# A change to a kernel

A Trainium2 kernel in Tile for eight cores. Each change is traced through the code before it is run; then its result is given, and at the end why.

## The inputs

From the reference program:

~~~python
kernel_name = 'mk_xattn_ffn_d1_seqx_r8_7ddd89'
~~~

The reference program's inputs, by name, type and shape, before any split over the cores:

~~~text
x: bfloat16 [64, 64, 256]
ctx_1024: bfloat16 [64, 64, 128]
L0_xattn_Wq: bfloat16 [256, 256]
L0_xattn_bq: bfloat16 [256]
L0_xattn_Wk: bfloat16 [128, 256]
L0_xattn_bk: bfloat16 [256]
L0_xattn_Wv: bfloat16 [128, 256]
L0_xattn_bv: bfloat16 [256]
L0_xattn_Wkv_dca: bfloat16 [128, 512]
L0_xattn_bkv_dca: bfloat16 [512]
L0_xattn_qn_w: bfloat16 [16]
L0_xattn_qn_b: bfloat16 [16]
L0_xattn_kn_w: bfloat16 [16]
L0_xattn_kn_b: bfloat16 [16]
L0_xattn_kn_dca_w: bfloat16 [16]
L0_xattn_kn_dca_b: bfloat16 [16]
L0_xattn_Wo: bfloat16 [256, 256]
L0_xattn_bo: bfloat16 [256]
L0_ffn_router_weight: bfloat16 [16, 256]
L0_ffn_e_bias: bfloat16 [16]
L0_ffn_w_up: bfloat16 [16, 256, 128]
L0_ffn_w_down: bfloat16 [16, 128, 256]
L0_ffn_shared_up: bfloat16 [256, 512]
L0_ffn_shared_down: bfloat16 [512, 256]
~~~

## The kernel

This version passes the check below.

~~~python
import numpy as np
import ml_dtypes
from concourse import bass, mybir
from concourse.libnrt import (
    PhysicalAddress,
    get_dma_mask_from_physical,
    logical_to_physical_core_id,
)
BF = mybir.dt.bfloat16
F32 = mybir.dt.float32
U32 = mybir.dt.uint32
ALU = mybir.AluOpType
ACT = mybir.ActivationFunctionType
AX = mybir.AxisListType.X
def input_shard_spec():
    ax = ("core_a", "core_b", "hbm")
    return {"x": (ax, None, None), "ctx_1024": (ax, None, None)}
def _consts():
    p = np.arange(128)
    ident = np.eye(128, dtype=np.float32)
    gsel = np.zeros((128, 4, 32), np.float32)
    for c in range(2):
        for h in range(8):
            gsel[16 * h:16 * h + 16, c, 8 * c + h] = 1 / 16
            gsel[16 * h:16 * h + 16, 2 + c, 16 + 8 * c + h] = 1 / 16
    dsel = np.zeros((128, 2, 32), np.float32)
    rsel = np.zeros((128, 2, 128), np.float32)
    for j in range(32):
        g, cc, eo = (j >> 2) & 1, (j >> 1) & 1, j & 1
        for key in range(64):
            if (key >= 48) == bool(g):
                dsel[64 * eo + key, cc, j] = 1
                if j < 8:
                    rsel[j::32, cc, 64 * eo + key] = 1
    e = np.zeros((32, 2, 2, 128), np.float32)
    for c in range(2):
        for h in range(8):
            e[8 * c + h, 0, c, 16 * h:16 * h + 16] = 1
            e[16 + 8 * c + h, 1, c, 16 * h:16 * h + 16] = 0.25
    msk = np.zeros((128, 2, 256), np.float32)
    n = np.arange(256) % 64
    msk[0, 1] = n < 48
    msk[1, 1] = n >= 48
    msk[2, 0] = 1
    ca = np.concatenate([a.reshape(128, -1) for a in (ident, gsel, dsel, rsel, msk)], 1)
    ones = np.ones((32, 128), np.float32)
    cb = np.concatenate([a.reshape(32, -1) for a in (e, ones)], 1)
    iota = np.broadcast_to(np.arange(16, dtype=np.float32), (128, 16))
    lt = np.zeros((4, 4), np.float32)
    for g in range(4):
        for j in range(g):
            lt[g, j] = 1
    em = np.stack([(p % 32 < 16), (p % 32 >= 16)], 1).astype(np.float32)
    cf = np.concatenate([iota, np.broadcast_to(lt.reshape(1, 16), (128, 16)), em], 1)
    bf = ml_dtypes.bfloat16
    return ca.astype(bf), cb.astype(bf), np.ascontiguousarray(cf, np.float32)
def kernel(tc, ins, outs):
    from contextlib import ExitStack
    with ExitStack() as es:
        _body(tc, ins, outs, es)
def _body(tc, ins, outs, es):
    nc = tc.nc
    V, S, G, T, D = nc.vector, nc.scalar, nc.gpsimd, nc.tensor, nc.sync
    ap = lambda t: t[tuple(slice(None) for _ in t.shape)]
    A = lambda n: ap(ins["L0_xattn_" + n])
    Fw = lambda n: ap(ins["L0_ffn_" + n])
    ca_np, cb_np, cf_np = _consts()
    ca_d = nc.inline_tensor(ca_np, name="ca_c")
    cb_d = nc.inline_tensor(cb_np, name="cb_c")
    cf_d = nc.inline_tensor(cf_np, name="cf_c")
    cp = es.enter_context(tc.sbuf_pool(name="const", bufs=1))
    wp = es.enter_context(tc.sbuf_pool(name="work", bufs=2))
    ps = es.enter_context(tc.psum_pool(name="ps", bufs=1))
    def mm(out, lhsT, rhs, start=True, stop=True):
        T.matmul(out, lhsT, rhs, start=start, stop=stop, skip_group_check=True)
    S.preload_act_table_set("natural_log_exp_and_others")
    junk = cp.tile([128, 512], BF, name="junk")
    V.memset(junk[:], 0.0)
    xt = cp.tile([128, 4, 256], BF, name="xt")
    ct = cp.tile([128, 4, 128], BF, name="ct")
    ca = cp.tile([128, ca_np.shape[1]], BF, name="ca")
    cb = cp.tile([32, cb_np.shape[1]], BF, name="cb")
    cf = cp.tile([128, cf_np.shape[1]], F32, name="cf")
    wq = cp.tile([128, 2, 256], BF, name="wq")
    wk = cp.tile([128, 2, 256], BF, name="wk")
    wd = cp.tile([128, 512], BF, name="wd")
    wo = cp.tile([128, 2, 256], BF, name="wo")
    R = cp.tile([3, 2, 256], BF, name="R")
    nw = cp.tile([32, 3, 16], BF, name="nw")
    qb = cp.tile([128, 1], BF, name="qb")
    eb = cp.tile([128, 16], BF, name="eb")
    bo = cp.tile([1, 256], BF, name="bo")
    rw = cp.tile([16, 256], BF, name="rw")
    wup = cp.tile([128, 16, 2, 128], BF, name="wup")
    wdn = cp.tile([128, 16, 256], BF, name="wdn")
    shu = cp.tile([128, 2, 512], BF, name="shu")
    shd = cp.tile([128, 4, 256], BF, name="shd")
    xf = ap(ins["x"]).rearrange("b t d -> (b t) d").rearrange("(t p) d -> p t d", p=128)
    cxf = ap(ins["ctx_1024"]).rearrange("b t d -> (b t) d").rearrange("(t p) d -> p t d", p=128)
    row = lambda ap: ap.rearrange("(o n) -> o n", o=1)
    rr = cp.tile([1, 512], BF, name="rr")
    G.memset(R[:], 0.0)
    D.dma_start(out=xt[:, 0:2], in_=xf[:, 0:2])
    S.dma_start(out=wq[:], in_=A("Wq").rearrange("(c p) n -> p c n", p=128))
    D.dma_start(out=ca[:], in_=ca_d[:, :])
    S.dma_start(out=ct[:], in_=cxf)
    D.dma_start(out=xt[:, 2:4], in_=xf[:, 2:4])
    S.dma_start(out=wk[:, 0], in_=A("Wk"))
    D.dma_start(out=wk[:, 1], in_=A("Wv"))
    S.dma_start(out=wd[:], in_=A("Wkv_dca"))
    D.dma_start(out=R[2:3, 0], in_=row(A("bq")))
    for i, nm in enumerate(("bk", "bv")):
        D.dma_start(out=rr[:, 256 * i:256 * i + 256], in_=row(A(nm)))
    D.dma_start(out=R[1:2], in_=A("bkv_dca").rearrange("(o t n) -> o t n", o=1, t=2))
    D.dma_start(out=cb[:], in_=cb_d[:, :])
    for i, nm in enumerate(("qn_w", "kn_w", "kn_dca_w")):
        D.dma_start(out=nw[:, i], in_=A(nm).partition_broadcast(32))
    D.dma_start(out=qb[:], in_=row(A("qn_b")).rearrange("o (n i) -> o n i", i=1).broadcast_to([8, 16, 1]))
    D.dma_start(out=rw[:], in_=Fw("router_weight"))
    D.dma_start(out=wo[:], in_=A("Wo").rearrange("(c p) n -> p c n", p=128))
    D.dma_start(out=bo[:], in_=row(A("bo")))
    D.dma_start(out=cf[:], in_=cf_d[:, :])
    D.dma_start(out=eb[:], in_=Fw("e_bias").partition_broadcast(128))
    D.dma_start(out=shu[:], in_=Fw("shared_up").rearrange("(p c) n -> p c n", c=2))
    D.dma_start(out=shd[:], in_=Fw("shared_down").rearrange("(k p) n -> p k n", p=128))
    for i in range(2):
        s8 = slice(8 * i, 8 * i + 8)
        D.dma_start(out=wup[:, s8], in_=Fw("w_up")[s8].rearrange("e (p c) n -> p e c n", c=2))
        D.dma_start(out=wdn[:, s8], in_=Fw("w_down")[s8].rearrange("e p n -> p e n"))
    ident = ca[:, 0:128]
    gsel = ca[:, 128:256].rearrange("p (k n) -> p k n", n=32)
    dsel = ca[:, 256:320].rearrange("p (k n) -> p k n", n=32)
    rsel = ca[:, 320:576].rearrange("p (k n) -> p k n", n=128)
    ebase = cb[:, 0:512].rearrange("p (q c n) -> p q c n", q=2, c=2)
    msk = ca[:, 576:1088].rearrange("p (q n) -> p q n", q=2)
    ones = cb[0:32, 512:640]
    iota = cf[:, 0:16]
    ltm = cf[:, 16:32].rearrange("p (a b) -> p a b", a=4)
    em = cf[:, 32:34]
    eps5 = cp.tile([128, 1], F32, name="eps5")
    eps6 = cp.tile([128, 1], F32, name="eps6")
    V.memset(eps5[:], 1e-5)
    V.memset(eps6[:], 1e-6)
    vbd = [cp.tile([128, 4, 8, 2, 16], BF, name=f"vbd{h}") for h in range(2)]
    mx = [cp.tile([128, 2, 4, 32], BF, name=f"mx{h}") for h in range(2)]
    ctm = cp.tile([128, 8, 2, 64], BF, name="ctm")
    ctd = cp.tile([128, 8, 2, 64], BF, name="ctd")
    for t in [ctm, ctd] + vbd + mx:
        G.memset(t[:], 0.0)
    recv = cp.tile([128, 2, 8, 512], BF, name="recv")
    G.memset(recv[:], 0.0)
    osb = [cp.tile([128, 512], BF, name=f"osb{h}") for h in range(2)]
    def warm(h, n):
        t = ps.tile([128, 512], F32, name="wm", tag=f"mm{h}", bufs=2)
        for _ in range(n):
            mm(t[:], junk[:, 0:128], junk[:])
    def ln_stats(src, nm):
        st = wp.tile([128, 2, 6], F32, name="st" + nm)
        mv = wp.tile([128, 2, 2], F32, name="mv" + nm)
        for t in range(2):
            V.bn_stats(out=st[:, t], in_=src[:, t])
            V.bn_aggr(out=mv[:, t], in_=st[:, t])
        rs = wp.tile([128, 2], F32, name="rs" + nm)
        S.activation(rs[:], mv[:, :, 1], ACT.Ln, bias=eps5[:])
        S.activation(rs[:], rs[:], ACT.Exp, scale=-0.5)
        return mv, rs
    def ln1(h):
        x2 = xt[:, 2 * h:2 * h + 2]
        mv, rs = ln_stats(x2, "1")
        xh = wp.tile([128, 2, 256], BF, name="xh")
        for t in range(2):
            V.tensor_scalar(xh[:, t], x2[:, t], mv[:, t, 0:1], rs[:, t:t + 1], ALU.subtract, ALU.mult)
        return xh
    xhs = [ln1(0)]
    wqc = cp.tile([128, 2, 256], BF, name="wqc")
    wkc = cp.tile([128, 256], BF, name="wkc")
    wdc = cp.tile([128, 256], BF, name="wdc")
    bc = cp.tile([128, 256], BF, name="bc")
    V.memset(bc[:], 0.0)
    wkv = wk[:].rearrange("p a (h t d) -> p (a h) t d", t=2, d=16)
    def centre(dst, src, parts, n, nm):
        sm = cp.tile([parts, n], F32, name="sm" + nm)
        V.tensor_reduce(out=sm[:], in_=src, axis=AX, op=ALU.add)
        V.scalar_tensor_tensor(out=dst, in0=sm[:].unsqueeze(2).broadcast_to([parts, n, 16]),
                               scalar=-1.0 / 16, in1=src, op0=ALU.mult, op1=ALU.add)
    g16 = lambda ap: ap.rearrange("p (h d) -> p h d", d=16)
    for c in range(2):
        centre(g16(wqc[:, c]), g16(wq[:, c]), 128, 16, f"q{c}")
    centre(g16(wkc[:]), wkv[:, :, 0], 128, 16, "k")
    centre(g16(wdc[:]), g16(wd[:, 0:256]), 128, 16, "d")
    V.tensor_copy(out=R[0:1].rearrange("o t (h d) -> o t h d", d=16),
                  in_=rr[:].rearrange("o (h t d) -> o t h d", t=2, d=16))
    centre(g16(bc[0:3]), g16(R[:, 0]), 3, 16, "b")
    ew = cp.tile([32, 3, 2, 128], BF, name="ew")
    for i, qk in enumerate((0, 1, 1)):
        V.tensor_tensor(out=ew[:, i].rearrange("p c (h d) -> p (c h) d", d=16),
                        in0=ebase[:, qk].rearrange("p c (h d) -> p (c h) d", d=16),
                        in1=nw[:, i].unsqueeze(1).broadcast_to([32, 16, 16]), op=ALU.mult)
    qbf = cp.tile([128, 1], F32, name="qbf")
    V.tensor_copy(out=qbf[:], in_=qb[:])
    identf = cp.tile([128, 128], F32, name="identf")
    V.tensor_copy(out=identf[:], in_=ident)
    vc_ps = ps.tile([128, 2], F32, name="vc_ps", tag="mm1", bufs=2)
    for c in range(2):
        mm(vc_ps[:, c:c + 1], R[0:2, 1, 128 * c:128 * c + 128], ones[0:2, 0:1])
    vcol = cp.tile([128, 2], F32, name="vcol")
    V.tensor_copy(out=vcol[:], in_=vc_ps[:])
    rw_ps = ps.tile([128, 2, 16], BF, name="rw_ps", tag="mm1", bufs=2)
    for c in range(2):
        T.transpose(rw_ps[:, c], rw[:, c::2], ident[0:16, 0:16])
    rwt = cp.tile([128, 2, 16], BF, name="rwt")
    V.tensor_copy(out=rwt[:], in_=rw_ps[:])
    xhs.append(ln1(1))
    for i in range(2):
        cps = ps.tile([128, 4, 64], BF, name="cps", tag="mm1", bufs=2)
        for t in range(2):
            T.transpose(cps[:, 2 * t:2 * t + 2].rearrange("p b k -> p (b k)"), ct[:, 2 * i + t], ident)
        b4 = slice(4 * i, 4 * i + 4)
        for dst, ks in ((ctm, slice(0, 48)), (ctd, slice(48, 64))):
            for dup in range(2):
                V.tensor_copy(out=dst[:, b4, dup, ks], in_=cps[:, :, ks])
    def attention(h):
        b0 = 4 * h
        x2 = xt[:, 2 * h:2 * h + 2]
        xh = xhs[h]
        xT = wp.tile([128, 2, 256], BF, name="xT")
        xps = ps.tile([128, 2, 256], BF, name="xps", tag=f"mm{h}", bufs=2)
        for c in range(2):
            for t in range(2):
                T.transpose(xps[:, c, 128 * t:128 * t + 128], xh[:, t, 128 * c:128 * c + 128], ident)
        S.copy(xT[:], xps[:])
        yield
        qp = ps.tile([128, 2, 256], F32, name="qp", tag=f"mm{h}", bufs=2)
        kp = ps.tile([128, 2, 256], F32, name="kp", tag=f"mm{h}", bufs=2)
        cm = ctm[:, b0:b0 + 4, 0, :]
        cd = ctd[:, b0:b0 + 4, 0, :]
        for c in range(2):
            cs = slice(128 * c, 128 * c + 128)
            mm(kp[:, c].rearrange("p (b k) -> p b k", k=64), wkc[:, cs], cm, True, False)
            mm(kp[:, c].rearrange("p (b k) -> p b k", k=64), wdc[:, cs], cd, False, False)
            mm(kp[:, c], bc[:, cs], msk[:, 1], False, True)
        for c in range(2):
            cs = slice(128 * c, 128 * c + 128)
            mm(qp[:, c], wqc[:, 0, cs], xT[:, 0], True, False)
            mm(qp[:, c], wqc[:, 1, cs], xT[:, 1], False, False)
            mm(qp[:, c], bc[:, cs], msk[:, 0], False, True)
        ksb = wp.tile([128, 2, 256], BF, name="ksb")
        qsb = wp.tile([128, 2, 256], BF, name="qsb")
        ksq = wp.tile([128, 2, 256], BF, name="ksq")
        qsq = wp.tile([128, 2, 256], BF, name="qsq")
        S.activation(ksq[:], kp[:], ACT.Square)
        S.copy(ksb[:], kp[:])
        S.activation(qsq[:], qp[:], ACT.Square)
        V.tensor_copy(out=qsb[:], in_=qp[:])
        yield
        vp = ps.tile([32, 256], F32, name="vp", tag=f"mm{h}", bufs=2)
        for i in range(2):
            mm(vp[:], gsel[:, 2 + i], ksq[:, i], i == 0, False)
        for i in range(2):
            mm(vp[:], gsel[:, i], qsq[:, i], False, i == 1)
        lv = wp.tile([32, 256], F32, name="lv")
        rq = wp.tile([32, 256], BF, name="rq")
        S.activation(lv[:], vp[:], ACT.Ln, bias=eps6[0:32])
        S.activation(rq[:], lv[:], ACT.Exp, scale=-0.5)
        kb = ps.tile([128, 2, 4, 64], F32, name="kb", tag=f"mm{h}", bufs=2)
        qbp = ps.tile([128, 2, 256], F32, name="qbp", tag=f"mm{h}", bufs=2)
        rqv = rq[:].rearrange("p (b k) -> p b k", k=64)
        for c in range(2):
            mm(kb[:, c, :, 0:48], ew[:, 1, c], rqv[:, :, 0:48])
            mm(kb[:, c, :, 48:64], ew[:, 2, c], rqv[:, :, 48:64])
        for c in range(2):
            mm(qbp[:, c], ew[:, 0, c], rq[:])
        kz = wp.tile([128, 2, 4, 64], BF, name="kz")
        V.tensor_tensor(out=kz[:], in0=ksb[:].rearrange("p c (b k) -> p c b k", k=64), in1=kb[:], op=ALU.mult)
        kk = wp.tile([128, 2, 4, 2, 64], BF, name="kk")
        for eo in range(2):
            V.tensor_scalar(kk[:, :, :, eo, :], kz[:], em[:, eo:eo + 1], None, ALU.mult)
        qn = wp.tile([128, 2, 256], BF, name="qn")
        V.tensor_tensor(out=qn[:], in0=qsb[:], in1=qbp[:], op=ALU.mult)
        V.tensor_scalar(qn[:], qn[:], qbf[:], None, ALU.add)
        yield
        for b2 in range(2):
            vps = ps.tile([128, 2, 256], F32, name="vps", tag=f"mm{h}", bufs=2)
            for b in range(2):
                lm = ctm[:, b0 + 2 * b2 + b].rearrange("p a k -> p (a k)")
                ld = ctd[:, b0 + 2 * b2 + b].rearrange("p a k -> p (a k)")
                for a in range(2):
                    mm(vps[:, b, 128 * a:128 * a + 128].rearrange("p (h d) -> p h d", d=16), lm,
                       wkv[:, 8 * a:8 * a + 8, 1], a == 0, False)
                mm(vps[:, b], ld, wd[:, 256:512], False, True)
            vv = vps[:].rearrange("p b (h e d) -> p b h e d", e=2, d=16)
            S.copy(vbd[h][0:64, 2 * b2:2 * b2 + 2, :, 0], vv[0:64, :, :, 0])
            S.copy(vbd[h][64:128, 2 * b2:2 * b2 + 2, :, 1], vv[64:128, :, :, 1])
        yield
        rq_ = [slice(32 * r, 32 * r + 32) for r in range(4)]
        for rp in range(2):
            stt = [ps.tile([128, 2, 2, 128], F32, name="stt", tag=f"s{h}{k}") for k in range(2)]
            for b in range(4):
                for c in range(2):
                    for k in range(2):
                        rs_ = rq_[2 * rp + k]
                        mm(stt[k][64 * (b % 2):64 * (b % 2) + 64, b // 2, c], qn[rs_, c, 64 * b:64 * b + 64],
                           kk[rs_, c, b].rearrange("p e k -> p (e k)"))
            for k in range(2):
                sv = stt[k][:].rearrange("p t c (e k) -> p t c e k", e=2)
                for g, ks in ((0, slice(0, 48)), (1, slice(48, 64))):
                    V.tensor_reduce(out=mx[h][:, :, 2 * rp + k, 4 * g:4 * g + 4],
                                    in_=sv[:, :, :, :, ks].rearrange("p t c e k -> p t (c e) k"), axis=AX, op=ALU.max)
        mps = ps.tile([128, 2, 128], BF, name="mps", tag=f"mm{h}", bufs=2)
        for t in range(2):
            T.transpose(mps[:, t], mx[h][:, t].rearrange("p r k -> p (r k)"), ident)
        mT = wp.tile([128, 256], BF, name="mT")
        S.mul(mT[:], mps[:].rearrange("p t n -> p (t n)"), -1.0)
        yield
        pT = [wp.tile([128, 2, 256], BF, name=f"pT{r}") for r in range(4)]
        for rp in range(2):
            st = [ps.tile([128, 2, 4, 64], F32, name="st", tag=f"s{h}{k}") for k in range(2)]
            for c in range(2):
                for k in range(2):
                    rs_ = rq_[2 * rp + k]
                    mm(st[k][:, c].rearrange("p b k -> p (b k)"), rsel[rs_, c], mT[rs_, :], c == 0, False)
            for c in range(2):
                for b in range(4):
                    for k in range(2):
                        rs_ = rq_[2 * rp + k]
                        mm(st[k][:, c, b], kk[rs_, c, b].rearrange("p e k -> p (e k)"),
                           qn[rs_, c, 64 * b:64 * b + 64], False, True)
            for k in range(2):
                S.activation(pT[2 * rp + k][:], st[k][:].rearrange("p c b k -> p c (b k)"), ACT.Exp)
        yield
        dp = ps.tile([128, 256], F32, name="dp", tag=f"mm{h}", bufs=2)
        for c in range(2):
            for r in range(4):
                mm(dp[rq_[r]], dsel[:, c], pT[r][:, c], c == 0, c == 1)
        ld_ = wp.tile([128, 256], F32, name="ld_")
        rd = wp.tile([128, 256], BF, name="rd")
        S.activation(ld_[:], dp[:], ACT.Ln)
        S.activation(rd[:], ld_[:], ACT.Exp, scale=-1.0)
        yield
        pn = [wp.tile([128, 2, 256], BF, name=f"pn{r}") for r in range(4)]
        for rp in range(2):
            rb = [ps.tile([128, 2, 256], F32, name="rb", tag=f"s{h}{k}") for k in range(2)]
            for c in range(2):
                for k in range(2):
                    rs_ = rq_[2 * rp + k]
                    mm(rb[k][:, c], rsel[rs_, c], rd[rs_, :])
            for k in range(2):
                r = 2 * rp + k
                V.tensor_tensor(out=pn[r][:], in0=pT[r][:], in1=rb[k][:], op=ALU.mult)
        yield
        cT = ps.tile([128, 2, 4, 64], F32, name="cT", tag=f"mm{h}", bufs=2)
        for c in range(2):
            for b in range(4):
                for r in range(4):
                    mm(cT[rq_[r], c, b], vbd[h][:, b, 4 * c + r].rearrange("p e d -> p (e d)"),
                       pn[r][:, c, 64 * b:64 * b + 64])
        chi = wp.tile([128, 2, 256], BF, name="chi")
        clo = wp.tile([128, 2, 256], BF, name="clo")
        for c in range(2):
            cv = cT[:, c].rearrange("p b k -> p (b k)")
            S.activation(chi[:, c], cv, ACT.Identity, bias=vcol[:, c:c + 1])
            V.scalar_tensor_tensor(out=clo[:, c], in0=cv, scalar=vcol[:, c:c + 1], in1=chi[:, c],
                                   op0=ALU.add, op1=ALU.subtract)
        yield
        yp = ps.tile([128, 2, 256], F32, name="yp", tag=f"mm{h}", bufs=2)
        for t in range(2):
            ts = slice(128 * t, 128 * t + 128)
            mm(yp[:, t], ones[0:1, :], bo[:], True, False)
            for c in range(2):
                mm(yp[:, t], chi[:, c, ts], wo[:, c], False, False)
            for c in range(2):
                mm(yp[:, t], clo[:, c, ts], wo[:, c], False, c == 1)
        x1 = wp.tile([128, 2, 256], F32, name="x1")
        V.tensor_tensor(out=x1[:], in0=yp[:], in1=x2, op=ALU.add)
        mv, rs = ln_stats(x1, "2")
        yield
        xh2 = wp.tile([128, 2, 256], F32, name="xh2")
        for t in range(2):
            V.tensor_scalar(xh2[:, t], x1[:, t], mv[:, t, 0:1], rs[:, t:t + 1], ALU.subtract, ALU.mult)
        tp = ps.tile([128, 2, 256], F32, name="tp", tag=f"mm{h}", bufs=2)
        for c in range(2):
            for t in range(2):
                T.transpose(tp[:, c, 128 * t:128 * t + 128], xh2[:, t, c::2], identf[:])
        xhi = wp.tile([128, 2, 256], BF, name="xhi")
        xlo = wp.tile([128, 2, 256], BF, name="xlo")
        S.copy(xhi[:], tp[:])
        V.tensor_tensor(out=xlo[:], in0=tp[:], in1=xhi[:], op=ALU.subtract)
        yield xhi, x1
        lp = ps.tile([128, 2, 16], F32, name="lp", tag=f"mm{h}", bufs=2)
        for t in range(2):
            ts = slice(128 * t, 128 * t + 128)
            n = 0
            for src in (xhi, xlo):
                for c in range(2):
                    mm(lp[:, t], src[:, c, ts], rwt[:, c], n == 0, n == 3)
                    n += 1
        w = lambda shape, nm, dt=F32: wp.tile([128] + shape, dt, name=nm)
        sc = w([2, 16], "sc")
        S.activation(sc[:], lp[:], ACT.Exp, scale=-1.0)
        V.tensor_scalar(sc[:], sc[:], 1.0, None, ALU.add)
        V.reciprocal(sc[:], sc[:])
        s = w([2, 4, 4], "s")
        V.tensor_tensor(out=s[:].rearrange("p t g k -> p t (g k)"), in0=sc[:],
                        in1=eb[:].unsqueeze(1).broadcast_to([128, 2, 16]), op=ALU.add)
        pr = w([8, 6], "pr")
        sg = s[:].rearrange("p t g k -> p (t g) k")
        V.tensor_tensor(out=pr[:, :, 0:3], in0=sg[:, :, 0:3], in1=sg[:, :, 1:4], op=ALU.add)
        V.tensor_tensor(out=pr[:, :, 3:5], in0=sg[:, :, 0:2], in1=sg[:, :, 2:4], op=ALU.add)
        V.tensor_tensor(out=pr[:, :, 5:6], in0=sg[:, :, 0:1], in1=sg[:, :, 3:4], op=ALU.add)
        gs = w([2, 4], "gs")
        V.tensor_reduce(out=gs[:].rearrange("p t g -> p (t g)"), in_=pr[:], axis=AX, op=ALU.max)
        yield
        gt = w([2, 4, 4], "gt")
        ge = w([2, 4, 4], "ge")
        sh = [128, 2, 4, 4]
        oth = gs[:].unsqueeze(2).broadcast_to(sh)
        own = gs[:].unsqueeze(3).broadcast_to(sh)
        V.tensor_tensor(out=gt[:], in0=oth, in1=own, op=ALU.is_gt)
        V.tensor_tensor(out=ge[:], in0=oth, in1=own, op=ALU.is_equal)
        V.tensor_tensor(out=ge[:], in0=ge[:], in1=ltm.unsqueeze(1).broadcast_to(sh), op=ALU.mult)
        V.tensor_tensor(out=gt[:], in0=gt[:], in1=ge[:], op=ALU.add)
        cnt = w([2, 4], "cnt")
        V.tensor_reduce(out=cnt[:], in_=gt[:], axis=AX, op=ALU.add)
        ms = w([2, 4, 4], "ms")
        V.scalar_tensor_tensor(out=ms[:], in0=cnt[:].unsqueeze(3).broadcast_to(sh), scalar=1.5, in1=s[:],
                               op0=ALU.is_lt, op1=ALU.mult)
        m8 = w([2, 8], "m8")
        i8 = w([2, 8], "i8", U32)
        for t in range(2):
            mst = ms[:, t].rearrange("p g k -> p (g k)")
            V.max(out=m8[:, t], in_=mst)
            V.max_index(out=i8[:, t], in_max=m8[:, t], in_values=mst)
        fi = w([2, 2], "fi")
        V.tensor_copy(out=fi[:], in_=i8[:, :, 0:2])
        eq = w([2, 2, 16], "eq")
        sh2 = [128, 2, 2, 16]
        V.tensor_tensor(out=eq[:], in0=iota.unsqueeze(1).unsqueeze(1).broadcast_to(sh2),
                        in1=fi[:].unsqueeze(3).broadcast_to(sh2), op=ALU.is_equal)
        wt = w([2, 16], "wt")
        V.tensor_tensor(out=wt[:], in0=eq[:, :, 0], in1=eq[:, :, 1], op=ALU.add)
        V.tensor_tensor(out=wt[:], in0=wt[:], in1=sc[:], op=ALU.mult)
        dn = w([2], "dn")
        V.tensor_reduce(out=dn[:], in_=wt[:], axis=AX, op=ALU.add)
        V.tensor_scalar(dn[:], dn[:], 1e-20, None, ALU.add)
        V.reciprocal(dn[:], dn[:])
        cw = w([2, 16], "cw", BF)
        V.tensor_tensor(out=cw[:], in0=wt[:], in1=dn[:].unsqueeze(2).broadcast_to([128, 2, 16]), op=ALU.mult)
        cwp = ps.tile([16, 256], BF, name="cwp", tag=f"mm{h}", bufs=2)
        for t in range(2):
            T.transpose(cwp[:, 128 * t:128 * t + 128], cw[:, t], ident)
        cwT = wp.tile([16, 256], BF, name="cwT")
        S.copy(cwT[:], cwp[:])
        D.dma_start(out=cwd[h][:], in_=cwT[:])
        for k in range(4):
            (D, S)[k % 2].dma_start(out=cbb[h][:, 4 * k:4 * k + 4].rearrange("p e n -> p (e n)"),
                                    in_=cwd[h][4 * k:4 * k + 4].rearrange("e n -> (e n)").partition_broadcast(128))
        yield
    dp_ = es.enter_context(tc.tile_pool(name="dram", bufs=1, space=bass.MemoryType.DRAM))
    cwd = [dp_.tile([16, 256], BF, name=f"cwd{h}") for h in range(2)]
    cbb = [cp.tile([128, 16, 256], BF, name=f"cbb{h}") for h in range(2)]
    def ffn(h, x1, xhi):
        acc = ps.tile([128, 2, 256], F32, name="acc", tag=f"s{h}0")
        first = [True]
        pend = []
        def up(i, shared):
            hp = ps.tile([128, 2, 256], F32, name="hp", tag=f"s{h}1" if i % 3 == 2 else f"mm{h}",
                         bufs=1 if i % 3 == 2 else 2)
            for e in range(2):
                j = 2 * i + e
                for c in range(2):
                    wt = shu[:, c, 128 * j:128 * j + 128] if shared else wup[:, j, c]
                    mm(hp[:, e], wt, xhi[:, c], c == 0, c == 1)
            r = wp.tile([128, 2, 256], BF, name="r_", bufs=4)
            S.activation(r[:], hp[:], ACT.Relu)
            a = wp.tile([128, 2, 256], BF, name="a_", bufs=4)
            if shared:
                G.tensor_tensor(out=a[:], in0=r[:], in1=r[:], op=ALU.mult)
            else:
                rc = wp.tile([128, 2, 256], BF, name="rc_", bufs=4)
                V.tensor_tensor(out=rc[:], in0=r[:], in1=cbb[h][:, 2 * i:2 * i + 2], op=ALU.mult)
                (G if i % 2 else V).tensor_tensor(out=a[:], in0=r[:], in1=rc[:], op=ALU.mult)
            return a, i, shared
        def down(a, i, shared):
            for e in range(2):
                j = 2 * i + e
                wt = shd[:, j] if shared else wdn[:, j]
                for t in range(2):
                    mm(acc[:, t], a[:, e, 128 * t:128 * t + 128], wt, first[0], False)
                    first[0] = False
        for i, shared in [(0, True), (1, True)] + [(i, False) for i in range(8)]:
            pend.append(up(i, shared))
            if len(pend) > 2:
                down(*pend.pop(0))
            yield
        for p in pend:
            down(*p)
        V.tensor_tensor(out=osb[h][:].rearrange("p (t n) -> p t n", t=2), in0=acc[:], in1=x1[:], op=ALU.add)
    def send(h, cc):
        for arm in tc.SwitchCoreId([mybir.EngineType.Pool]):
            rank = arm.logical % 8
            if rank == 0:
                if h == 0:
                    cc.wait_entry_barrier(synchronizes=[recv[:]])
                cc.wait_inc(cc.sems[h], 80, acquire=[recv[:, h]])
            else:
                tgt = logical_to_physical_core_id(arm.logical - rank, arm.node_id_4, trn_type="TRN2")
                pa = PhysicalAddress.from_phys(tgt, node_id=arm.node_id_4)
                mask = get_dma_mask_from_physical(arm.pa.phys, tgt)
                cc.remote_dma(recv[:, h, rank], osb[h][:], remote_sem=cc.sems[h], pid=pa.pnc,
                              routing_id=pa.rid, dma_engine_mask=mask)
    def store(h):
        out = ap(outs[0]).rearrange("b t d -> (b t) d").rearrange("(r h t p) d -> p h r t d", h=2, t=2, p=128)
        for t in range(2):
            cs = slice(256 * t, 256 * t + 256)
            eng = (D, S)[t]
            eng.dma_start(out=out[:, h, 0, t], in_=osb[h][:, cs])
            eng.dma_start(out=out[:, h, 1:8, t], in_=recv[:, h, 1:8, cs])
    at = [attention(h) for h in range(2)]
    ff = [None, None]
    live = [True, True]
    while any(live):
        for h in range(2):
            if live[h]:
                v = next(at[h], 0)
                if v == 0:
                    live[h] = False
                elif v:
                    ff[h] = ffn(h, v[1], v[0])
    for h in range(2):
        for _ in range(2):
            next(ff[h], 0)
    warm(0, 8)
    for _ in ff[0]:
        pass
    for _ in range(3):
        next(ff[1], 0)
    with tc.collective(replica_groups=[list(range(8))], shared_outs=[recv[:]], sems=2) as cc:
        send(0, cc)
        for _ in ff[1]:
            pass
        send(1, cc)
    store(0)
    store(1)
~~~

## The check

Each version is built for the chip and then run in the instruction-level simulator with its race detector on. The run must end, and the outputs must be finite and agree with the reference within bounds. A version can fail by a data race, a semaphore race, a deadlock, NaN or inf, wrong values, a read of memory that it has not written, or a refusal by the build. The simulator fills memory that was never written with NaN and refuses most reads of bytes that still belong to an earlier tile. Tile gives a tile its slot at its first write; tiles of one tag take their slots in the order in which the code first writes them, while other ready work may be reordered; a deadlock over slots is found when the kernel is built.

## Change 1, to the kernel above

~~~diff
--- before.py
+++ after.py
@@ -18,11 +18,7 @@
 def _consts():
     p = np.arange(128)
     ident = np.eye(128, dtype=np.float32)
-    gsel = np.zeros((128, 4, 32), np.float32)
-    for c in range(2):
-        for h in range(8):
-            gsel[16 * h:16 * h + 16, c, 8 * c + h] = 1 / 16
-            gsel[16 * h:16 * h + 16, 2 + c, 16 + 8 * c + h] = 1 / 16
+    gblk = np.kron(np.eye(8), np.ones((16, 16))).astype(np.float32) / 16
     dsel = np.zeros((128, 2, 32), np.float32)
     rsel = np.zeros((128, 2, 128), np.float32)
     for j in range(32):
@@ -32,19 +28,16 @@
                 dsel[64 * eo + key, cc, j] = 1
                 if j < 8:
                     rsel[j::32, cc, 64 * eo + key] = 1
-    e = np.zeros((32, 2, 2, 128), np.float32)
-    for c in range(2):
-        for h in range(8):
-            e[8 * c + h, 0, c, 16 * h:16 * h + 16] = 1
-            e[16 + 8 * c + h, 1, c, 16 * h:16 * h + 16] = 0.25
     msk = np.zeros((128, 2, 256), np.float32)
     n = np.arange(256) % 64
     msk[0, 1] = n < 48
     msk[1, 1] = n >= 48
     msk[2, 0] = 1
-    ca = np.concatenate([a.reshape(128, -1) for a in (ident, gsel, dsel, rsel, msk)], 1)
-    ones = np.ones((32, 128), np.float32)
-    cb = np.concatenate([a.reshape(32, -1) for a in (e, ones)], 1)
+    ca = np.concatenate([a.reshape(128, -1) for a in (ident, gblk, dsel, rsel, msk)], 1)
+    cb = np.zeros((128, 6, 128), np.float32)
+    for k in range(6):
+        cb[k, k] = 1
+    cb = cb.reshape(128, -1)
     iota = np.broadcast_to(np.arange(16, dtype=np.float32), (128, 16))
     lt = np.zeros((4, 4), np.float32)
     for g in range(4):
@@ -79,17 +72,16 @@
     xt = cp.tile([128, 4, 256], BF, name="xt")
     ct = cp.tile([128, 4, 128], BF, name="ct")
     ca = cp.tile([128, ca_np.shape[1]], BF, name="ca")
-    cb = cp.tile([32, cb_np.shape[1]], BF, name="cb")
+    cb = cp.tile([128, cb_np.shape[1]], BF, name="cb")
     cf = cp.tile([128, cf_np.shape[1]], F32, name="cf")
     wq = cp.tile([128, 2, 256], BF, name="wq")
     wk = cp.tile([128, 2, 256], BF, name="wk")
     wd = cp.tile([128, 512], BF, name="wd")
-    wo = cp.tile([128, 2, 256], BF, name="wo")
+    wo = cp.tile([128, 2, 258], BF, name="wo")
     R = cp.tile([3, 2, 256], BF, name="R")
-    nw = cp.tile([32, 3, 16], BF, name="nw")
-    qb = cp.tile([128, 1], BF, name="qb")
+    prm = cp.tile([128, 4], BF, name="prm")
     eb = cp.tile([128, 16], BF, name="eb")
-    bo = cp.tile([1, 256], BF, name="bo")
+    bo = cp.tile([128, 258], BF, name="bo")
     rw = cp.tile([16, 256], BF, name="rw")
     wup = cp.tile([128, 16, 2, 128], BF, name="wup")
     wdn = cp.tile([128, 16, 256], BF, name="wdn")
@@ -100,6 +92,9 @@
     row = lambda ap: ap.rearrange("(o n) -> o n", o=1)
     rr = cp.tile([1, 512], BF, name="rr")
     G.memset(R[:], 0.0)
+    G.memset(bo[:], 0.0)
+    ones = cp.tile([128, 128], BF, name="ones")
+    G.memset(ones[:], 1.0)
     D.dma_start(out=xt[:, 0:2], in_=xf[:, 0:2])
     S.dma_start(out=wq[:], in_=A("Wq").rearrange("(c p) n -> p c n", p=128))
     D.dma_start(out=ca[:], in_=ca_d[:, :])
@@ -112,28 +107,26 @@
     for i, nm in enumerate(("bk", "bv")):
         D.dma_start(out=rr[:, 256 * i:256 * i + 256], in_=row(A(nm)))
     D.dma_start(out=R[1:2], in_=A("bkv_dca").rearrange("(o t n) -> o t n", o=1, t=2))
-    D.dma_start(out=cb[:], in_=cb_d[:, :])
-    for i, nm in enumerate(("qn_w", "kn_w", "kn_dca_w")):
-        D.dma_start(out=nw[:, i], in_=A(nm).partition_broadcast(32))
-    D.dma_start(out=qb[:], in_=row(A("qn_b")).rearrange("o (n i) -> o n i", i=1).broadcast_to([8, 16, 1]))
+    D.dma_start(out=cf[:], in_=cf_d[:, :])
+    for i, nm in enumerate(("qn_w", "qn_b", "kn_w", "kn_dca_w")):
+        D.dma_start(out=prm[:, i:i + 1], in_=row(A(nm)).rearrange("o (n i) -> o n i", i=1).broadcast_to([8, 16, 1]))
     D.dma_start(out=rw[:], in_=Fw("router_weight"))
-    D.dma_start(out=wo[:], in_=A("Wo").rearrange("(c p) n -> p c n", p=128))
-    D.dma_start(out=bo[:], in_=row(A("bo")))
-    D.dma_start(out=cf[:], in_=cf_d[:, :])
+    D.dma_start(out=wo[:, :, 0:256], in_=A("Wo").rearrange("(c p) n -> p c n", p=128))
+    D.dma_start(out=bo[0:1, 0:256], in_=row(A("bo")))
     D.dma_start(out=eb[:], in_=Fw("e_bias").partition_broadcast(128))
     D.dma_start(out=shu[:], in_=Fw("shared_up").rearrange("(p c) n -> p c n", c=2))
     D.dma_start(out=shd[:], in_=Fw("shared_down").rearrange("(k p) n -> p k n", p=128))
+    D.dma_start(out=cb[:], in_=cb_d[:, :])
     for i in range(2):
         s8 = slice(8 * i, 8 * i + 8)
         D.dma_start(out=wup[:, s8], in_=Fw("w_up")[s8].rearrange("e (p c) n -> p e c n", c=2))
         D.dma_start(out=wdn[:, s8], in_=Fw("w_down")[s8].rearrange("e p n -> p e n"))
     ident = ca[:, 0:128]
-    gsel = ca[:, 128:256].rearrange("p (k n) -> p k n", n=32)
+    gblk = ca[:, 128:256]
     dsel = ca[:, 256:320].rearrange("p (k n) -> p k n", n=32)
     rsel = ca[:, 320:576].rearrange("p (k n) -> p k n", n=128)
-    ebase = cb[:, 0:512].rearrange("p (q c n) -> p q c n", q=2, c=2)
     msk = ca[:, 576:1088].rearrange("p (q n) -> p q n", q=2)
-    ones = cb[0:32, 512:640]
+    sel = cb[:].rearrange("p (e n) -> p e n", n=128)
     iota = cf[:, 0:16]
     ltm = cf[:, 16:32].rearrange("p (a b) -> p a b", a=4)
     em = cf[:, 32:34]
@@ -143,12 +136,12 @@
     V.memset(eps6[:], 1e-6)
     vbd = [cp.tile([128, 4, 8, 2, 16], BF, name=f"vbd{h}") for h in range(2)]
     mx = [cp.tile([128, 2, 4, 32], BF, name=f"mx{h}") for h in range(2)]
+    cwz = [cp.tile([128, 256], BF, name=f"cwz{h}") for h in range(2)]
     ctm = cp.tile([128, 8, 2, 64], BF, name="ctm")
     ctd = cp.tile([128, 8, 2, 64], BF, name="ctd")
-    for t in [ctm, ctd] + vbd + mx:
+    for t in [ctm, ctd]:
         G.memset(t[:], 0.0)
     recv = cp.tile([128, 2, 8, 512], BF, name="recv")
-    G.memset(recv[:], 0.0)
     osb = [cp.tile([128, 512], BF, name=f"osb{h}") for h in range(2)]
     def warm(h, n):
         t = ps.tile([128, 512], F32, name="wm", tag=f"mm{h}", bufs=2)
@@ -164,12 +157,15 @@
         S.activation(rs[:], mv[:, :, 1], ACT.Ln, bias=eps5[:])
         S.activation(rs[:], rs[:], ACT.Exp, scale=-0.5)
         return mv, rs
+    xc = [cp.tile([128, 2, 256], F32, name=f"xc{h}") for h in range(2)]
+    mvx = []
     def ln1(h):
         x2 = xt[:, 2 * h:2 * h + 2]
         mv, rs = ln_stats(x2, "1")
         xh = wp.tile([128, 2, 256], BF, name="xh")
         for t in range(2):
             V.tensor_scalar(xh[:, t], x2[:, t], mv[:, t, 0:1], rs[:, t:t + 1], ALU.subtract, ALU.mult)
+        mvx.append(mv)
         return xh
     xhs = [ln1(0)]
     wqc = cp.tile([128, 2, 256], BF, name="wqc")
@@ -178,26 +174,26 @@
     bc = cp.tile([128, 256], BF, name="bc")
     V.memset(bc[:], 0.0)
     wkv = wk[:].rearrange("p a (h t d) -> p (a h) t d", t=2, d=16)
-    def centre(dst, src, parts, n, nm):
+    def centre(eng, dst, src, parts, n, nm):
         sm = cp.tile([parts, n], F32, name="sm" + nm)
         V.tensor_reduce(out=sm[:], in_=src, axis=AX, op=ALU.add)
-        V.scalar_tensor_tensor(out=dst, in0=sm[:].unsqueeze(2).broadcast_to([parts, n, 16]),
-                               scalar=-1.0 / 16, in1=src, op0=ALU.mult, op1=ALU.add)
+        eng.scalar_tensor_tensor(out=dst, in0=sm[:].unsqueeze(2).broadcast_to([parts, n, 16]),
+                                 scalar=-1.0 / 16, in1=src, op0=ALU.mult, op1=ALU.add)
     g16 = lambda ap: ap.rearrange("p (h d) -> p h d", d=16)
     for c in range(2):
-        centre(g16(wqc[:, c]), g16(wq[:, c]), 128, 16, f"q{c}")
-    centre(g16(wkc[:]), wkv[:, :, 0], 128, 16, "k")
-    centre(g16(wdc[:]), g16(wd[:, 0:256]), 128, 16, "d")
+        centre(V, g16(wqc[:, c]), g16(wq[:, c]), 128, 16, f"q{c}")
     V.tensor_copy(out=R[0:1].rearrange("o t (h d) -> o t h d", d=16),
                   in_=rr[:].rearrange("o (h t d) -> o t h d", t=2, d=16))
-    centre(g16(bc[0:3]), g16(R[:, 0]), 3, 16, "b")
-    ew = cp.tile([32, 3, 2, 128], BF, name="ew")
-    for i, qk in enumerate((0, 1, 1)):
-        V.tensor_tensor(out=ew[:, i].rearrange("p c (h d) -> p (c h) d", d=16),
-                        in0=ebase[:, qk].rearrange("p c (h d) -> p (c h) d", d=16),
-                        in1=nw[:, i].unsqueeze(1).broadcast_to([32, 16, 16]), op=ALU.mult)
-    qbf = cp.tile([128, 1], F32, name="qbf")
-    V.tensor_copy(out=qbf[:], in_=qb[:])
+    centre(V, g16(bc[0:3]), g16(R[:, 0]), 3, 16, "b")
+    centre(G, g16(wkc[:]), wkv[:, :, 0], 128, 16, "k")
+    centre(G, g16(wdc[:]), g16(wd[:, 0:256]), 128, 16, "d")
+    for t in vbd + mx + cwz + [recv]:
+        G.memset(t[:], 0.0)
+    prf = cp.tile([128, 4], F32, name="prf")
+    V.tensor_copy(out=prf[:], in_=prm[:])
+    kw = cp.tile([128, 2, 2], F32, name="kw")
+    for i in range(2):
+        V.tensor_scalar(kw[:, i], em, prf[:, 2 + i:3 + i], 0.25, ALU.mult, ALU.mult)
     identf = cp.tile([128, 128], F32, name="identf")
     V.tensor_copy(out=identf[:], in_=ident)
     vc_ps = ps.tile([128, 2], F32, name="vc_ps", tag="mm1", bufs=2)
@@ -211,6 +207,15 @@
     rwt = cp.tile([128, 2, 16], BF, name="rwt")
     V.tensor_copy(out=rwt[:], in_=rw_ps[:])
     xhs.append(ln1(1))
+    def mean_cols(t, parts, n, nm):
+        m = cp.tile([parts, n], F32, name="mc" + nm)
+        src = t.rearrange("p (c n) -> p c n", c=n)
+        V.tensor_reduce(out=m[:], in_=src[:, :, 0:256], axis=AX, op=ALU.add)
+        V.tensor_scalar(src[:, :, 256], m[:], 1.0 / 256, None, ALU.mult)
+        V.scalar_tensor_tensor(out=src[:, :, 257], in0=m[:], scalar=1.0 / 256, in1=src[:, :, 256],
+                               op0=ALU.mult, op1=ALU.subtract)
+    mean_cols(wo[:].rearrange("p c n -> p (c n)"), 128, 2, "w")
+    mean_cols(bo[0:1, :], 1, 1, "b")
     for i in range(2):
         cps = ps.tile([128, 4, 64], BF, name="cps", tag="mm1", bufs=2)
         for t in range(2):
@@ -223,6 +228,8 @@
         b0 = 4 * h
         x2 = xt[:, 2 * h:2 * h + 2]
         xh = xhs[h]
+        for t in range(2):
+            G.tensor_scalar(xc[h][:, t], x2[:, t], mvx[h][:, t, 0:1], None, ALU.subtract)
         xT = wp.tile([128, 2, 256], BF, name="xT")
         xps = ps.tile([128, 2, 256], BF, name="xps", tag=f"mm{h}", bufs=2)
         for c in range(2):
@@ -236,57 +243,50 @@
         cd = ctd[:, b0:b0 + 4, 0, :]
         for c in range(2):
             cs = slice(128 * c, 128 * c + 128)
+            mm(qp[:, c], wqc[:, 0, cs], xT[:, 0], True, False)
+            mm(qp[:, c], wqc[:, 1, cs], xT[:, 1], False, False)
+            mm(qp[:, c], bc[:, cs], msk[:, 0], False, True)
+        for c in range(2):
+            cs = slice(128 * c, 128 * c + 128)
             mm(kp[:, c].rearrange("p (b k) -> p b k", k=64), wkc[:, cs], cm, True, False)
             mm(kp[:, c].rearrange("p (b k) -> p b k", k=64), wdc[:, cs], cd, False, False)
             mm(kp[:, c], bc[:, cs], msk[:, 1], False, True)
-        for c in range(2):
-            cs = slice(128 * c, 128 * c + 128)
-            mm(qp[:, c], wqc[:, 0, cs], xT[:, 0], True, False)
-            mm(qp[:, c], wqc[:, 1, cs], xT[:, 1], False, False)
-            mm(qp[:, c], bc[:, cs], msk[:, 0], False, True)
         ksb = wp.tile([128, 2, 256], BF, name="ksb")
         qsb = wp.tile([128, 2, 256], BF, name="qsb")
         ksq = wp.tile([128, 2, 256], BF, name="ksq")
         qsq = wp.tile([128, 2, 256], BF, name="qsq")
+        S.activation(qsq[:], qp[:], ACT.Square)
+        V.tensor_copy(out=qsb[:], in_=qp[:])
         S.activation(ksq[:], kp[:], ACT.Square)
         S.copy(ksb[:], kp[:])
-        S.activation(qsq[:], qp[:], ACT.Square)
-        V.tensor_copy(out=qsb[:], in_=qp[:])
-        yield
-        vp = ps.tile([32, 256], F32, name="vp", tag=f"mm{h}", bufs=2)
-        for i in range(2):
-            mm(vp[:], gsel[:, 2 + i], ksq[:, i], i == 0, False)
-        for i in range(2):
-            mm(vp[:], gsel[:, i], qsq[:, i], False, i == 1)
-        lv = wp.tile([32, 256], F32, name="lv")
-        rq = wp.tile([32, 256], BF, name="rq")
-        S.activation(lv[:], vp[:], ACT.Ln, bias=eps6[0:32])
-        S.activation(rq[:], lv[:], ACT.Exp, scale=-0.5)
-        kb = ps.tile([128, 2, 4, 64], F32, name="kb", tag=f"mm{h}", bufs=2)
-        qbp = ps.tile([128, 2, 256], F32, name="qbp", tag=f"mm{h}", bufs=2)
-        rqv = rq[:].rearrange("p (b k) -> p b k", k=64)
-        for c in range(2):
-            mm(kb[:, c, :, 0:48], ew[:, 1, c], rqv[:, :, 0:48])
-            mm(kb[:, c, :, 48:64], ew[:, 2, c], rqv[:, :, 48:64])
-        for c in range(2):
-            mm(qbp[:, c], ew[:, 0, c], rq[:])
+        yield
+        def rnorm(sq, nm):
+            vp = ps.tile([128, 2, 256], F32, name="vp" + nm, tag=f"mm{h}", bufs=2)
+            for c in range(2):
+                mm(vp[:, c], gblk, sq[:, c])
+            lv = wp.tile([128, 2, 256], F32, name="lv" + nm)
+            rq = wp.tile([128, 2, 256], BF, name="rq" + nm)
+            S.activation(lv[:], vp[:], ACT.Ln, bias=eps6[:])
+            S.activation(rq[:], lv[:], ACT.Exp, scale=-0.5)
+            return rq
+        rq = rnorm(qsq, "q")
+        qn = wp.tile([128, 2, 256], BF, name="qn")
+        V.tensor_tensor(out=qn[:], in0=qsb[:], in1=rq[:], op=ALU.mult)
+        V.tensor_scalar(qn[:], qn[:], prf[:, 0:1], prf[:, 1:2], ALU.mult, ALU.add)
+        rk = rnorm(ksq, "k")
         kz = wp.tile([128, 2, 4, 64], BF, name="kz")
-        V.tensor_tensor(out=kz[:], in0=ksb[:].rearrange("p c (b k) -> p c b k", k=64), in1=kb[:], op=ALU.mult)
+        V.tensor_tensor(out=kz[:].rearrange("p c b k -> p c (b k)"), in0=ksb[:], in1=rk[:], op=ALU.mult)
         kk = wp.tile([128, 2, 4, 2, 64], BF, name="kk")
         for eo in range(2):
-            V.tensor_scalar(kk[:, :, :, eo, :], kz[:], em[:, eo:eo + 1], None, ALU.mult)
-        qn = wp.tile([128, 2, 256], BF, name="qn")
-        V.tensor_tensor(out=qn[:], in0=qsb[:], in1=qbp[:], op=ALU.mult)
-        V.tensor_scalar(qn[:], qn[:], qbf[:], None, ALU.add)
+            for i, ks in ((0, slice(0, 48)), (1, slice(48, 64))):
+                V.tensor_scalar(kk[:, :, :, eo, ks], kz[:, :, :, ks], kw[:, i, eo:eo + 1], None, ALU.mult)
         yield
         for b2 in range(2):
             vps = ps.tile([128, 2, 256], F32, name="vps", tag=f"mm{h}", bufs=2)
             for b in range(2):
                 lm = ctm[:, b0 + 2 * b2 + b].rearrange("p a k -> p (a k)")
                 ld = ctd[:, b0 + 2 * b2 + b].rearrange("p a k -> p (a k)")
-                for a in range(2):
-                    mm(vps[:, b, 128 * a:128 * a + 128].rearrange("p (h d) -> p h d", d=16), lm,
-                       wkv[:, 8 * a:8 * a + 8, 1], a == 0, False)
+                mm(vps[:, b].rearrange("p (h d) -> p h d", d=16), lm, wkv[:, :, 1], True, False)
                 mm(vps[:, b], ld, wd[:, 256:512], False, True)
             vv = vps[:].rearrange("p b (h e d) -> p b h e d", e=2, d=16)
             S.copy(vbd[h][0:64, 2 * b2:2 * b2 + 2, :, 0], vv[0:64, :, :, 0])
@@ -362,30 +362,44 @@
             V.scalar_tensor_tensor(out=clo[:, c], in0=cv, scalar=vcol[:, c:c + 1], in1=chi[:, c],
                                    op0=ALU.add, op1=ALU.subtract)
         yield
-        yp = ps.tile([128, 2, 256], F32, name="yp", tag=f"mm{h}", bufs=2)
+        x1c = wp.tile([128, 2, 256], F32, name="x1c")
+        x1m = wp.tile([128, 2, 256], F32, name="x1m")
+        ym = wp.tile([128, 2], F32, name="ym")
+        ms_ = wp.tile([128, 2], F32, name="ms_")
+        ssq = wp.tile([128, 2], F32, name="ssq")
+        sqj = wp.tile([128, 256], BF, name="sqj")
         for t in range(2):
             ts = slice(128 * t, 128 * t + 128)
-            mm(yp[:, t], ones[0:1, :], bo[:], True, False)
-            for c in range(2):
-                mm(yp[:, t], chi[:, c, ts], wo[:, c], False, False)
-            for c in range(2):
-                mm(yp[:, t], clo[:, c, ts], wo[:, c], False, c == 1)
-        x1 = wp.tile([128, 2, 256], F32, name="x1")
-        V.tensor_tensor(out=x1[:], in0=yp[:], in1=x2, op=ALU.add)
-        mv, rs = ln_stats(x1, "2")
-        yield
-        xh2 = wp.tile([128, 2, 256], F32, name="xh2")
-        for t in range(2):
-            V.tensor_scalar(xh2[:, t], x1[:, t], mv[:, t, 0:1], rs[:, t:t + 1], ALU.subtract, ALU.mult)
+            yp = ps.tile([128, 258], F32, name="yp", tag=f"mm{h}", bufs=2)
+            mm(yp[:], ones[:], bo[:], True, False)
+            for c in range(2):
+                mm(yp[:], chi[:, c, ts], wo[:, c], False, False)
+            for c in range(2):
+                mm(yp[:], clo[:, c, ts], wo[:, c], False, c == 1)
+            V.tensor_reduce(out=ym[:, t:t + 1], in_=yp[:, 256:258], axis=AX, op=ALU.add)
+            V.scalar_tensor_tensor(out=x1c[:, t], in0=yp[:, 0:256], scalar=ym[:, t:t + 1], in1=xc[h][:, t],
+                                   op0=ALU.subtract, op1=ALU.add)
+        yield
         tp = ps.tile([128, 2, 256], F32, name="tp", tag=f"mm{h}", bufs=2)
-        for c in range(2):
-            for t in range(2):
-                T.transpose(tp[:, c, 128 * t:128 * t + 128], xh2[:, t, c::2], identf[:])
+        for t in range(2):
+            for c in range(2):
+                T.transpose(tp[:, c, 128 * t:128 * t + 128], x1c[:, t, c::2], identf[:])
         xhi = wp.tile([128, 2, 256], BF, name="xhi")
         xlo = wp.tile([128, 2, 256], BF, name="xlo")
         S.copy(xhi[:], tp[:])
         V.tensor_tensor(out=xlo[:], in0=tp[:], in1=xhi[:], op=ALU.subtract)
-        yield xhi, x1
+        for t in range(2):
+            S.activation(sqj[:], x1c[:, t], ACT.Square, accum_out=ssq[:, t:t + 1])
+        lr = wp.tile([128, 2], F32, name="lr")
+        rs2 = wp.tile([128, 2], F32, name="rs2")
+        nrs = wp.tile([128, 2], F32, name="nrs")
+        S.activation(lr[:], ssq[:], ACT.Ln, bias=eps5[:], scale=1.0 / 256)
+        S.activation(nrs[:], lr[:], ACT.Exp, scale=-0.5)
+        G.tensor_scalar(nrs[:], nrs[:], -1.0, None, ALU.mult)
+        S.activation(rs2[:], lr[:], ACT.Exp, scale=-1.0)
+        G.tensor_tensor(out=ms_[:], in0=ym[:], in1=mvx[h][:, :, 0], op=ALU.add)
+        for t in range(2):
+            G.tensor_scalar(x1m[:, t], x1c[:, t], ms_[:, t:t + 1], None, ALU.add)
         lp = ps.tile([128, 2, 16], F32, name="lp", tag=f"mm{h}", bufs=2)
         for t in range(2):
             ts = slice(128 * t, 128 * t + 128)
@@ -396,7 +410,9 @@
                     n += 1
         w = lambda shape, nm, dt=F32: wp.tile([128] + shape, dt, name=nm)
         sc = w([2, 16], "sc")
-        S.activation(sc[:], lp[:], ACT.Exp, scale=-1.0)
+        for t in range(2):
+            S.activation(sc[:, t], lp[:, t], ACT.Exp, scale=nrs[:, t:t + 1])
+        yield xhi, x1m, rs2
         V.tensor_scalar(sc[:], sc[:], 1.0, None, ALU.add)
         V.reciprocal(sc[:], sc[:])
         s = w([2, 4, 4], "s")
@@ -448,17 +464,18 @@
         cwp = ps.tile([16, 256], BF, name="cwp", tag=f"mm{h}", bufs=2)
         for t in range(2):
             T.transpose(cwp[:, 128 * t:128 * t + 128], cw[:, t], ident)
-        cwT = wp.tile([16, 256], BF, name="cwT")
-        S.copy(cwT[:], cwp[:])
-        D.dma_start(out=cwd[h][:], in_=cwT[:])
-        for k in range(4):
-            (D, S)[k % 2].dma_start(out=cbb[h][:, 4 * k:4 * k + 4].rearrange("p e n -> p (e n)"),
-                                    in_=cwd[h][4 * k:4 * k + 4].rearrange("e n -> (e n)").partition_broadcast(128))
+        cwT = cwz[h]
+        S.copy(cwT[0:16, :], cwp[:])
+        D.dma_start(out=cwd[h][:], in_=cwT[0:16, :])
+        for k in range(2):
+            es_ = slice(6 + 5 * k, 11 + 5 * k)
+            (D, S)[k].dma_start(out=cbb[h][:, es_].rearrange("p e n -> p (e n)"),
+                                in_=cwd[h][es_].rearrange("e n -> (e n)").partition_broadcast(128))
         yield
     dp_ = es.enter_context(tc.tile_pool(name="dram", bufs=1, space=bass.MemoryType.DRAM))
     cwd = [dp_.tile([16, 256], BF, name=f"cwd{h}") for h in range(2)]
     cbb = [cp.tile([128, 16, 256], BF, name=f"cbb{h}") for h in range(2)]
-    def ffn(h, x1, xhi):
+    def ffn(h, xhi, x1m, rs2):
         acc = ps.tile([128, 2, 256], F32, name="acc", tag=f"s{h}0")
         first = [True]
         pend = []
@@ -476,8 +493,15 @@
             if shared:
                 G.tensor_tensor(out=a[:], in0=r[:], in1=r[:], op=ALU.mult)
             else:
+                if i < 3:
+                    cbp = ps.tile([128, 2, 256], F32, name="cbp", tag=f"mm{h}", bufs=2)
+                    for e in range(2):
+                        mm(cbp[:, e], sel[:, 2 * i + e], cwz[h][:])
+                    cbv = cbp[:]
+                else:
+                    cbv = cbb[h][:, 2 * i:2 * i + 2]
                 rc = wp.tile([128, 2, 256], BF, name="rc_", bufs=4)
-                V.tensor_tensor(out=rc[:], in0=r[:], in1=cbb[h][:, 2 * i:2 * i + 2], op=ALU.mult)
+                V.tensor_tensor(out=rc[:], in0=r[:], in1=cbv, op=ALU.mult)
                 (G if i % 2 else V).tensor_tensor(out=a[:], in0=r[:], in1=rc[:], op=ALU.mult)
             return a, i, shared
         def down(a, i, shared):
@@ -494,7 +518,9 @@
             yield
         for p in pend:
             down(*p)
-        V.tensor_tensor(out=osb[h][:].rearrange("p (t n) -> p t n", t=2), in0=acc[:], in1=x1[:], op=ALU.add)
+        for t in range(2):
+            V.scalar_tensor_tensor(out=osb[h][:, 256 * t:256 * t + 256], in0=acc[:, t], scalar=rs2[:, t:t + 1],
+                                   in1=x1m[:, t], op0=ALU.mult, op1=ALU.add)
     def send(h, cc):
         for arm in tc.SwitchCoreId([mybir.EngineType.Pool]):
             rank = arm.logical % 8
@@ -525,10 +551,9 @@
                 if v == 0:
                     live[h] = False
                 elif v:
-                    ff[h] = ffn(h, v[1], v[0])
-    for h in range(2):
-        for _ in range(2):
-            next(ff[h], 0)
+                    ff[h] = ffn(h, *v)
+                    for _ in range(2):
+                        next(ff[h], 0)
     warm(0, 8)
     for _ in ff[0]:
         pass
~~~

### Trace

1. Hunks in order.
- `_consts`: `gsel` becomes `gblk` [128,128]; `e` and the constant `ones` go; `cb` becomes [128,768] selectors.
- Tiles: `cb` on 128 partitions, `wo` [128,2,258], `bo` [128,258], `prm` replaces `nw`/`qb`; a memset `ones`.
- DMA order: `cf` earlier, `cb` later, four `prm` columns.
- New `cwz`, `xc`, `mvx`. The memsets of `vbd`, `mx`, `recv` move later, and `cwz` gets one there.
- `centre` takes an engine; `prf`, `kw`, `mean_cols` are new.
- Attention: `xc` on G; qp before kp; `rnorm` (tag mm{h}); one V-projection matmul instead of two.
- yp is one [128,258] tile per t; `x1c`, `x1m`, `rs2`, `nrs` replace the second layer norm's normalised tile.
- Gate: `cwT = cwz[h]`; `cbb` is loaded only for experts 6..15.
- ffn: `cbp` for i<3, final `rs2` scale, and the first two steps of `ffn` move into the loop.

2. Constants. ident is 128 columns and gblk 128, so `dsel` still starts at 256, `rsel` at 320, `msk` at 576. `gblk` has 1/16 on 16x16 blocks, so `mm(vp[:, c], gblk, sq[:, c])` gives every partition the mean square of its own head. `cb[k, k] = 1` makes row k of selector k all ones; `sel[:, 2 * i + e]` for i=0..2 reaches 0..5, exactly the six built.

3. Are the q/k weights on the right partitions? `prm` repeats the 16 values eight times, so partition 16h+d holds entry d. Columns are qn_w, qn_b, kn_w, kn_dca_w; q uses 0 and 1, and `kw[:, i]` uses 2+i with `em` and 0.25. Slice 0:48 takes kn_w and 48:64 takes kn_dca_w, as `ew[:, 1]` and `ew[:, 2]` did. There is one additional bf16 rounding in qn and in kz, which is small. `em` reads `cf`, whose DMA is written earlier.

4. Who writes each new operand? `ones` and all of `bo` are memset before bo's row DMA. `wo[:, :, 0:256]` comes by DMA, columns 256 and 257 by `mean_cols`; `bo` row 0 likewise. So the K=128 product `mm(yp[:], ones[:], bo[:], True, False)` sees row 0 plus zeros. `cwz` is memset whole and rows 0:16 are copied over, so K=128 with `sel` meets no NaN. `vbd`, `mx` and `recv` memsets are still written before attention and the collective. Closed.

5. Mean algebra. Column 256 is bf16(m/256) and column 257 the residue, so their sum recovers the mean of y closely. `x1c = yp - ym + xc` with `xc = x - mean(x)` is the centred residual. `ms_ = ym + mvx` and `x1m = x1c + ms_` give x1 back. `mvx[h]` is "mv1": allocated twice with bufs=2, no third call, so both stay live. `ssq/256 + eps5` is the old variance term.

6. Can the scale leave the ffn? Both shared and routed paths compute Relu squared. Since rs>0, relu(rs·x)² = rs²·relu(x)², and `rs2 = Exp(-lr)` is rs². The routed weight is linear. The final line uses `acc*rs2 + x1m`. The logits get `scale=nrs`, with nrs = -rs, in place of scale -1. `xhi` and `xlo` still split the fp32 transpose, so routing precision is kept. Values close.

7. Engine and memory legality. The G operations read `x2`, `mvx`, `x1c`, `ym`, `ms_`, `nrs`, `sm`, `wkv`, `wd`, `r`, `rc`, all in SBUF; the Trainium skill's PSUM page bars GpSimd from PSUM, and none touches it. On V, `in1=cbv` is the only PSUM input of the rc product, since r is in SBUF; the x1c line has only yp, the osb line only acc. The two-SBUF-input V operations all start at partition 0, so the quadrant hang does not arise. yp is 1032 bytes, within a 2 KiB bank. The accumulator `ssq` is fp32, as is `ym`. Whether the builder accepts `G.scalar_tensor_tensor` is not shown; its operands break no stated rule. Dependent G operations are elementwise on their own partitions, so each Q7 core reads what it wrote.

8. PSUM accumulation. qp c=0 finishes its three matmuls before c=1 starts; the start clears bits only, not data. In vps, `True, False` over all 256 columns then the `ld` stop, for b=0 wholly before b=1. The merged `wkv[:, :, 1]` has a uniform step: eight heads of 32 equal 256, the step of a. Each yp is one group in its own tile. cbp halves are single matmuls. The four fp32 transposes into tp do not accumulate. Closed.

9. Banks: mm0 and mm1 with two each, plus s00, s01, s10, s11: eight. No tag was added.

10. Slots in attention: xps, qp, kp, vpq, vpk, vps, ... share the two slots of mm{h}. vpq takes the slot of qp, released after qsq and qsb, or of kp, released after ksq and ksb, whichever is free first, and vpk the next one freed; all four readers are written before. yp, yp, tp, lp each drain in their own step. Then hp0, hp1 shared, then cwp: each hp is released by its Relu. No user waits on later code.

11. Does `a_` with bufs=4 jam? After both early starts the four slots hold h0's two and h1's two. The passing code had these four before `warm` as well, but the order must be traced. h0's next `a_` waits for down of h0's first, which T issues after hp(0), cbp(0); that down does not need the new a.
- i=0: mm0 holds wm then hp0, cbp0; rc0 runs, a0 waits on down(shared 0), which T can reach.
- i=1: hp1 takes hp0's slot after Relu; cbp1 needs cbp0 or hp1 free, given by rc0, which V runs before a0, or by hp1's Relu.
- i=2: hp in s01; cbp2 takes an mm0 slot freed by a Relu or an rc product.
- i=3..7: no cbp; hp5 waits for hp2's Relu. Each a(i) waits for the down two places back.
- For h1 the same with s11; h0's slots are all released by then.
No cycle.

12. Does acc collide? s{h}0 is first written by acc at the first down, on the third step, after attention's rb is read. hp reaches s{h}1 only at nonshared i=2 and 5. Closed.

13. cbb coverage: `es_` is 6..11 and 11..16; i=3 reads 6,7, i=5 reads 10,11 across both DMAs, i=7 reads 14,15. Experts 0..5 use cbp. The cwd write covers 16 rows before the reads, which Tile orders through the tile dependency.

14. Driver: `yield xhi, x1m, rs2` matches `ffn(h, xhi, x1m, rs2)` through `*v`. `sc` is assigned before the yield and used after. The collective, its two sends and store are untouched. SBUF growth is about 13 KiB per partition, with large tiles near 16 KiB each (`recv`, `cbb` pair) and a total far from 208 KiB.

15. Weighing: no certain fault was found. The riskiest new access is the K=128 read of `cwz` in the cbp matmul, closed by `for t in vbd + mx + cwz + [recv]` with its memset; the slot chain of step 11 closes because each down is independent of the newer a. Remaining doubt is the builder's view of the G `scalar_tensor_tensor` and the added rounding. The forecast is a pass.

Verdict before the run: it passes the check (chance of passing: 84 in 100).

### Result

The version was refused by the build.

~~~text
ValueError: I-205: Engine Pool is invalid for TensorScalarPtr instruction. Must be DVE. A scalar_tensor_tensor runs only on the Vector engine (DVE), and the compiler refuses the program. Use nc.vector.scalar_tensor_tensor
~~~

## Trying a fix

The message refuses a `scalar_tensor_tensor` on Pool: "Must be DVE". Steps 7 and 15 left exactly this open. The change gave `centre` an `eng` argument and issues `eng.scalar_tensor_tensor` with it. The calls for `wqc` and `bc` pass V, but those for `wkc` and `wdc` pass G, so two instructions reach the build on the engine that it refuses. Operands, shapes and memory play no part. A repair can put these two on the Vector engine. Changing the two call sites does so and keeps their new place after the `bc` call, along with the rest of the change. Every other printed `scalar_tensor_tensor` names V. The remaining G calls are `memset`, `tensor_scalar` and `tensor_tensor`; the advice in the message names none of these.

~~~diff
--- before.py
+++ after.py
@@ -186,6 +186,6 @@
                   in_=rr[:].rearrange("o (h t d) -> o t h d", t=2, d=16))
     centre(V, g16(bc[0:3]), g16(R[:, 0]), 3, 16, "b")
-    centre(G, g16(wkc[:]), wkv[:, :, 0], 128, 16, "k")
-    centre(G, g16(wdc[:]), g16(wd[:, 0:256]), 128, 16, "d")
+    centre(V, g16(wkc[:]), wkv[:, :, 0], 128, 16, "k")
+    centre(V, g16(wdc[:]), g16(wd[:, 0:256]), 128, 16, "d")
     for t in vbd + mx + cwz + [recv]:
         G.memset(t[:], 0.0)
~~~

With V in both calls no `scalar_tensor_tensor` is left on Pool, and the arithmetic is that of the passing kernel. No tile, slot or byte is added. The main risk is a second refusal hidden by the first: the instruction name TensorScalarPtr might also cover `G.tensor_scalar` with a per-partition scalar, as for `xc` and `x1m`. The advice speaks only of `scalar_tensor_tensor`, so a pass is more likely. Chance of passing: 77 in 100.

The patched version passed the check.

The run confirms that the two `centre` calls with G were the refused pairing. It also clears the doubt over `G.tensor_scalar`, whose calls stand unchanged. The patch cures the fault for the check; the patched version was not run on a chip. It gives up one part of the change, the subtraction for `wkc` and `wdc` on Pool. Writing V in place of `eng` inside `centre` would mend the same two instructions.

## Why change 1 failed

The deciding rule comes from the build's own message: a scalar_tensor_tensor "runs only on the Vector engine (DVE)". Before the change the helper wrote that engine into the line, as `V.scalar_tensor_tensor`, so no call of `centre` could choose another. The new parameter took that protection away. The first refused call is likely the one for `wkc`, which comes before the one for `wdc`.

On a chip. The build refuses this version, so no program exists and nothing reaches a chip.

The trace in hindsight. Step 7 left the deciding point open. It wrote: "Whether the builder accepts `G.scalar_tensor_tensor` is not shown; its operands break no stated rule", and so tested only the operands. The operation itself was never checked against its engine. The printed code gave a warning: every scalar_tensor_tensor in the kernel before the change is on V, while the compute calls on G are only `memset` and `tensor_tensor`, so `centre(G, ...)` introduced a new pairing of operation and engine. Step 15 named this pairing as remaining doubt, yet ranked the `cwz` read as the riskiest place.

Step 3 also misplaced the added rounding. `qn` is rounded to bf16 twice both before and after the change, and `kz` once in both. The additional rounding is in `kk`, where `kz` was multiplied by the 0/1 mask `em` before and is multiplied by `kw` now. This did not decide the result, since the patched version keeps those lines and passes.

To carry over. When a change moves an instruction to another engine through a parameter, check that the engine supports that very operation, not only that its operands lie in memory it can reach; scalar_tensor_tensor is Vector only.
